# A change to a kernel

A Trainium2 kernel in raw Bass for eight cores. Each change is traced through the code before it is run; then its result is given, and at the end why.

## The inputs

From the reference program:

~~~python
kernel_name = 'mk_recurrent_d1_jaxref_1024_e2ddec'
def setup_inputs(seed: int = 0):
    np.random.seed(seed)
    _w = jnp.asarray
    def _L0_attn_setup():
        import jax, jax.numpy as jnp
        import numpy as np
        D_MODEL = 1024
        N_HEAD = 16
        HEAD_DIM = D_MODEL // N_HEAD
        def _split_heads(x):
            B, L, D = x.shape
            return x.reshape(B, L, N_HEAD, HEAD_DIM).transpose(0, 2, 1, 3)
        key = jax.random.key(seed)
        ks = jax.random.split(key, 11)
        B, L = (1, 2048)
        s = 1.0 / np.sqrt(D_MODEL)
        return {'q': jax.random.normal(ks[0], (B, L, D_MODEL), jnp.float32), 'k': jax.random.normal(ks[1], (B, L, D_MODEL), jnp.float32), 'v': jax.random.normal(ks[2], (B, L, D_MODEL), jnp.float32), 'w_q': jax.random.normal(ks[3], (D_MODEL, D_MODEL), jnp.float32) * s, 'b_q': jax.random.normal(ks[4], (D_MODEL,), jnp.float32) * s, 'w_k': jax.random.normal(ks[5], (D_MODEL, D_MODEL), jnp.float32) * s, 'b_k': jax.random.normal(ks[6], (D_MODEL,), jnp.float32) * s, 'w_v': jax.random.normal(ks[7], (D_MODEL, D_MODEL), jnp.float32) * s, 'b_v': jax.random.normal(ks[8], (D_MODEL,), jnp.float32) * s, 'w_o': jax.random.normal(ks[9], (D_MODEL, D_MODEL), jnp.float32) * s, 'b_o': jax.random.normal(ks[10], (D_MODEL,), jnp.float32) * s}
    _L0_attn_in = _L0_attn_setup()
    def _L0_ffn_setup():
        import jax, jax.numpy as jnp
        import numpy as np
        TOP_K = 8
        CAPACITY = 512
        def _silu(x):
            return x * jax.nn.sigmoid(x)
        key = jax.random.key(seed)
        ks = jax.random.split(key, 7)
        B, S, H, E, I, Is = (2, 1024, 1024, 64, 512, 2048)
        s = 0.05
        return {'hidden_states': jax.random.normal(ks[0], (B, S, H), jnp.float32), 'gate_w': jax.random.normal(ks[1], (H, E), jnp.float32) * s, 'shared_gate_w': jax.random.normal(ks[2], (H, 1), jnp.float32) * s, 'shared_gate_up_w': jax.random.normal(ks[3], (H, 2 * Is), jnp.float32) * s, 'shared_down_w': jax.random.normal(ks[4], (Is, H), jnp.float32) * s, 'expert_gate_up_w': jax.random.normal(ks[5], (E, H, 2 * I), jnp.float32) * s, 'expert_down_w': jax.random.normal(ks[6], (E, I, H), jnp.float32) * s}
    _L0_ffn_in = _L0_ffn_setup()
    _d = {
        "L0_attn_q": _L0_attn_in["q"],
        "L0_attn_k": _L0_attn_in["k"],
        "L0_attn_v": _L0_attn_in["v"],
        "L0_attn_w_q": _L0_attn_in["w_q"],
        "L0_attn_b_q": _L0_attn_in["b_q"],
        "L0_attn_w_k": _L0_attn_in["w_k"],
        "L0_attn_b_k": _L0_attn_in["b_k"],
        "L0_attn_w_v": _L0_attn_in["w_v"],
        "L0_attn_b_v": _L0_attn_in["b_v"],
        "L0_attn_w_o": _L0_attn_in["w_o"],
        "L0_attn_b_o": _L0_attn_in["b_o"],
        "L0_ffn_gate_w": _L0_ffn_in["gate_w"],
        "L0_ffn_shared_gate_w": _L0_ffn_in["shared_gate_w"],
        "L0_ffn_shared_gate_up_w": _L0_ffn_in["shared_gate_up_w"],
        "L0_ffn_shared_down_w": _L0_ffn_in["shared_down_w"],
        "L0_ffn_expert_gate_up_w": _L0_ffn_in["expert_gate_up_w"],
        "L0_ffn_expert_down_w": _L0_ffn_in["expert_down_w"],
    }
    _x0 = _d["L0_attn_q"]
    _d["L0_attn_q"] = jax.random.normal(jax.random.fold_in(jax.random.key(seed), 1), (8, 4096, 1024), dtype=_x0.dtype)
    del _x0
    return _d
~~~

## The kernel

This version passes the check below. Parts that the changes do not touch are left out, as marked.

~~~python
import numpy as np
import ml_dtypes
import concourse.bass as bass
import concourse.mybir as mybir
from concourse.bass import IndirectOffsetOnAxis
from concourse.bass_utils import run_bass_kernel_spmd
F32 = mybir.dt.float32
BF16 = mybir.dt.bfloat16
I32 = mybir.dt.int32
ALU = mybir.AluOpType
AF = mybir.ActivationFunctionType
AXX = mybir.AxisListType.X
D = 1024
T = 32768
TC = 4096
NT = 32
GT = 256
NB = 8
KVL = 2048
NH = 16
# ... lines 21 to 27 stand in the diff
SCRATCH = 16384
EARLY = 12
XW = D // 2 + E
NPB = 6
class Steps:
# ... lines 33 to 37 left out
    def done(self, ins, sem=None):
        sem = self.own if sem is None else sem
        self.counted[sem] = self.counted.get(sem, 0) + 1
        ins.then_inc(sem, 1)
        self.last = (sem, self.counted[sem])
        return self.last
    def settle(self, step=None):
        step = self.last if step is None else step
        if step is not None:
            self.eng.wait_ge(step[0], step[1])
def build_nc():
# ... lines 49 to 68 left out
    d_cm = nc.dram_tensor("cmask", [128, 8], F32, kind="ExternalInput").ap()
    d_am = nc.dram_tensor("amat", [128, 1024], F32, kind="ExternalInput").ap()
    d_out = nc.dram_tensor("out", [TC, D], F32, kind="ExternalOutput").ap()
    d_xn = nc.dram_tensor("xn_scr", [TC + 128, XW], F32, kind="Internal").ap()
    d_xnfm = nc.dram_tensor("xnfm_scr", [D, TC], BF16, kind="Internal").ap()
# ... lines 74 to 80 stand in the diff
    c_id_b = nc.inline_tensor(np.eye(128).astype(ml_dtypes.bfloat16), name="c_id_b")
    c_one_b = nc.inline_tensor(np.ones((128, 128)).astype(ml_dtypes.bfloat16), name="c_one_b")
    c_mean = nc.inline_tensor(np.full((128, 128), 1.0 / D, np.float32), name="c_mean")
    c_tok = nc.inline_tensor((PAY - np.arange(TC)).astype(np.float32).reshape(NT, 128).T.copy(),
                             name="c_tok")
    c_dum = nc.inline_tensor(np.stack([TC + np.arange(128), PAY - TC - np.arange(128)],
                                      axis=1).astype(np.float32), name="c_dum")
# ... lines 88 to 90 left out
        def al(self, name, shape, dtype, align=64):
            itm = {F32: 4, BF16: 2, I32: 4}[dtype]
            per_part = int(np.prod(shape[1:])) * itm
            off = (self.cur + align - 1) // align * align
            self.cur = off + per_part
            return nc.alloc_sbuf_tensor_at(name, list(shape), dtype, offset=off)
    BASE = (nc.sbuf_base + 63) // 64 * 64
    TOP = nc.sbuf_top
    P = Alloc(BASE)
    s_id_f = P.al("s_id_f", [128, 128], F32)
    s_id_b = P.al("s_id_b", [128, 128], BF16)
    s_one_b = P.al("s_one_b", [128, 128], BF16)
# ... lines 103 to 111 left out
    s_dum = P.al("s_dum", [128, 2], F32)
    s_cst = P.al("s_cst", [128, 8], F32)
    s_tokid = P.al("s_tokid", [128, E], I32)
# ... lines 115 to 124 left out
    L_vm = a.al("L_vm", [64, TC], F32)
    s_vm = a.al("s_vm", [64, EARLY // 2 * 128], F32)
    L_a16 = a.al("L_a16", [64, 128], F32)
    L_vld = a.al("L_vld", [128, E], F32)
    L_val = a.al("L_val", [128, E], F32)
    L_tok = a.al("L_tok", [128, E], F32)
# ... lines 131 to 158 left out
    R_v2 = [a.al(f"R_v2{i}", [128, E], F32) for i in range(2)]
# ... lines 160 to 172 stand in the diff
    A_wo = a.al("A_wo", [128, 8 * D], BF16)
    A_brep = a.al("A_brep", [128, D], F32)
# ... lines 175 to 190 stand in the diff
    a = Alloc(G_base)
# ... lines 192 to 234 left out
    pbC = nc.alloc_psum_tensor("pbC", [128, 512], F32)
    pbD = nc.alloc_psum_tensor("pbD", [128, 512], F32)
    pbE = nc.alloc_psum_tensor("pbE", [128, 512], F32)
    pbF = nc.alloc_psum_tensor("pbF", [128, 512], F32)
    pb = [pbA[:, 0:512], pbA[:, 512:1024], pbB[:, 0:512], pbB[:, 512:1024],
          pbC[:], pbD[:]]
# ... lines 241 to 246 left out
    def sem(name):
        if name not in named:
            named[name] = spare.pop() if spare else nc.alloc_semaphore(name)
        return named[name]
# ... lines 251 to 268 left out
    with nc.Block() as block:
        @block.sync
        def _(sp):
# ... lines 272 to 274 left out
            sp.dma_start(out=s_id_f[:], in_=c_id_f.ap()).then_inc(cst_ld, 16)
            sp.dma_start(out=s_id_b[:], in_=c_id_b.ap()).then_inc(cst_ld, 16)
            sp.dma_start(out=s_one_b[:], in_=c_one_b.ap()).then_inc(cst_ld, 16)
            sp.dma_start(out=s_tok[:], in_=c_tok.ap()).then_inc(cst_ld, 16)
            sp.dma_start(out=s_dum[:], in_=c_dum.ap()).then_inc(cst_ld, 16)
# ... lines 280 to 328 left out
    def stage_route(tag, b_lo, b_hi, tiles, vm):
# ... lines 330 to 358 left out
        with nc.Block() as block:
# ... lines 360 to 455 left out
            def _(act):
                for s in range(last + 1):
# ... lines 458 to 463 left out
                    if s < tiles:
# ... lines 465 to 470 left out
                        act.activation(out=s_rstd[:, s:s + 1], in_=R_lnt[s % 2][:], func=AF.Exp,
                                       scale=-0.5).then_inc(rstd, 1)
# ... lines 473 to 479 left out
                    if s >= 3 and s % 2 == 1 and (s - 3) // 2 < ng:
# ... lines 481 to 485 left out
                        act.activation(out=R_ex[g % 2][:], in_=R_uo[g % 2][:], func=AF.Exp,
                                       bias=R_nmx[g % 2][:], scale=s_rstd[:, j:j + 1]).then_inc(ex, 1)
# ... lines 488 to 499 left out
            def _(vector):
                dv = Steps(vector, dv_own)
                for s in range(last + 1):
# ... lines 503 to 546 left out
                    if route and o % 2 == 1:
# ... lines 548 to 558 left out
                        dv.done(vector.tensor_reduce(out=R_uo[q][:],
                                                     in_=R_sel8[:].rearrange("p (r e) -> p e r", r=8),
                                                     axis=AXX, op=ALU.add))
# ... lines 562 to 572 left out
                    if s >= 3 and s % 2 == 1 and (s - 3) // 2 < ng:
# ... lines 574 to 598 left out
                        dv.done(vector.reciprocal(out=R_inv[q][:], in_=R_sum[q][:]))
                        dv.settle()
                        if g >= 2:
                            vector.wait_ge(w_st[q], 16 * (g // 2))
                        dv.done(vector.scalar_tensor_tensor(
# ... lines 604 to 610 stand in the diff
        rem_dv = sem(tag + "_rem_dv")
        rem_pe = sem(tag + "_rem_pe")
        vm_st = sem(tag + "_vm_st")
        with nc.Block() as block:
            if first:
                @block.sync
                def _(sp):
                    sp.wait_ge(rem_dv, 1)
                    sp.dma_start(out=d_vm, in_=vm).then_inc(vm_st, 16)
                    sp.wait_ge(vm_st, 16)
# ... lines 621 to 627 stand in the diff
                              L_one[:], start=True, stop=True).then_inc(rem_pe, 1)
# ... lines 629 to 638 stand in the diff
                if first:
                    dv.settle()
                    dv.done(vector.memset(L_one[:], 1.0))
                    dv.done(vector.tensor_reduce(out=L_rem[:], in_=vm, axis=AXX, op=ALU.max))
                    dv.settle()
# ... lines 644 to 657 stand in the diff
                    dv.settle()
                    dv.done(vector.tensor_scalar(out=L_min[:], in0=L_min[:], scalar1=CAP - 0.5,
                                                 scalar2=None, op0=ALU.is_lt))
                    dv.settle()
# ... lines 662 to 667 left out
    def stage_experts(tag):
# ... lines 669 to 681 left out
        with nc.Block() as block:
            @block.gpsimd
            def _(pool):
                pool.wait_ge(y_zeroed, 16 * (TC // 128 + 1))
                for e in range(E + 3):
                    if e < E:
# ... lines 688 to 691 left out
                        pool.indirect_dma_start(
                            out=C_eb[p][:], out_offset=None, in_=d_xn[:, :],
                            in_offset=IndirectOffsetOnAxis(ap=s_tokid[:, e:e + 1], axis=0)).then_inc(gather[p], 16)
# ... lines 695 to 704 left out
                    if e >= 3:
# ... lines 706 to 709 left out
                        pool.indirect_dma_start(
                            out=d_yacc[:, :],
                            out_offset=IndirectOffsetOnAxis(ap=s_tokid[:, o:o + 1], axis=0),
                            in_=C_ebo[o % 2][:], in_offset=None, compute_op=ALU.add).then_inc(sc[o % 2], 16)
# ... lines 714 to 767 left out
            def _(act):
                for e in range(E):
# ... lines 770 to 772 left out
                    act.copy(out=C_ebt[e % 2][:], in_=pbh[0][0:128, 0:1024]).then_inc(tp_cp, 1)
# ... lines 774 to 778 left out
            def _(vector):
                for e in range(E + 2):
                    if e >= 2:
# ... lines 782 to 789 left out
                        vector.tensor_scalar(out=C_ebo[o % 2][:, 512:1024], in0=pb[3][0:128, 0:512],
                                             scalar1=w, scalar2=None, op0=ALU.mult).then_inc(out_dv, 1)
# ... lines 792 to 797 left out
                    if e < E:
                        vector.wait_ge(si, e + 1)
                        if e >= 2:
                            vector.wait_ge(at_pe, e - 1)
# ... lines 802 to 808 stand in the diff
    x_gu_ld = [sem(f"x_gu_ld{i}") for i in range(2)]
# ... lines 810 to 817 stand in the diff
                       .rearrange("(p a) n -> p a n", p=128)).then_inc(x_gu_ld[e % 2], 16)
# ... lines 819 to 822 left out
    NP = NH // 2
# ... lines 824 to 833 stand in the diff
    v_act = sem("kvq_v_act")
    q_dv = sem("kvq_q_dv")
    q_st = [sem(f"kvq_q_st{i}") for i in range(4)]
    ones_pool = sem("kvq_ones")
    with nc.Block() as block:
        @block.gpsimd
        def _(pool):
            def weights(dst, src, done):
                pool.dma_start(out=dst[:].rearrange("p (c n) -> p c n", c=8),
                               in_=src.rearrange("(p c) n -> p c n", p=128)).then_inc(done, 16)
            weights(A_w[0], d_wk, w_ld[0])
# ... lines 845 to 855 stand in the diff
            for e in range(3):
                expert_rows(pool, e)
# ... lines 858 to 871 stand in the diff
                        m = b * 8 + oc
# ... lines 873 to 880 left out
                sp.wait_ge(q_st[i], 16 * 16)
# ... lines 882 to 892 stand in the diff
                    if m >= 4:
# ... lines 894 to 896 left out
                        elif o < 64:
                            if o % 2:
                                pe.wait_ge(v_dv, (o - 31) // 2)
                            else:
                                pe.wait_ge(v_act, (o - 30) // 2)
                        else:
                            pe.wait_ge(q_dv, o - 63)
                    bank = pb[m % 4]
                    for i in range(8):
# ... lines 906 to 908 left out
                        else:
                            mm = pe.matmul(bank[0:128, 0:512],
                                           src[:, i * 512 + (g // 2) * 128:i * 512 + (g // 2 + 1) * 128],
                                           A_w[1][:, i * D + (g % 2) * 512:i * D + (g % 2 + 1) * 512],
                                           start=(i == 0), stop=(i == 7))
                    mm.then_inc(kvq_pe, 1)
        @block.scalar
# ... lines 916 to 923 stand in the diff
            for m in range(128):
                if m < 32 or m >= 64 or m % 2:
                    vector.wait_ge(kvq_pe, m + 1)
                if m < 32:
                    sl, oc = m // 8, m % 8
                    vector.tensor_scalar(out=A_kh[oc][:, sl * 512:(sl + 1) * 512], in0=pb[m % 4][0:128, 0:512],
                                         scalar1=s_bk[:, oc:oc + 1], scalar2=None, op0=ALU.add).then_inc(k_dv, 1)
# ... lines 931 to 938 stand in the diff
                        vector.wait_ge(q_st[q % 4], 16 * (q // 4))
                    vector.tensor_scalar(out=A_qo[q % 4][:], in0=pb[m % 4][0:128, 0:512],
                                         scalar1=s_bq[:, q % 8:q % 8 + 1], scalar2=None, op0=ALU.add).then_inc(q_dv, 1)
            vector.wait_ge(k_dv, 32)
            vector.wait_ge(v_dv, 16)
    NS = NB * NP
# ... lines 945 to 960 left out
# ... lines 961 to 970 stand in the diff
    s_st = [sem("at_s_st0"), sem("at_s_st1")]
    x_tp = sem("x_tp")
    x_ebt = sem("x_ebt")
    x_gate = sem("x_gate")
    x_up = sem("x_up")
    x_th = sem("x_th")
    x_t1 = sem("x_t1")
    x_act = sem("x_act")
    x_at = sem("x_at")
    x_actT = sem("x_actT")
    x_dn = sem("x_dn")
    x_out = sem("x_out")
    x_add = [sem("x_add0"), sem("x_add1")]
    x_own = sem("x_own")
    fil = [pbE[:], pbF[:]]
    OP0 = 9
    LAST = NS + OP0
    with nc.Block() as block:
        @block.gpsimd
        def _(pool):
            pool.dma_start(out=A_wo[:].rearrange("p (c n) -> p c n", c=8),
                           in_=d_wo.rearrange("(c p) n -> p c n", p=128)).then_inc(wo_ld, 16)
            for e in range(E):
# ... lines 994 to 998 left out
                pool.wait_ge(x_out, 2 * (e + 1))
                if e + 3 < E:
                    expert_rows(pool, e + 3)
                if e:
# ... lines 1003 to 1010 stand in the diff
            for i in range(2):
                pool.wait_ge(x_gu_ld[i], 16 * (E // 2))
                pool.wait_ge(x_dw_ld[i], 16 * (E // 2))
                pool.wait_ge(x_add[i], 16 * (E // 2))
        @block.sync
        def _(sp):
            sp.dma_start(out=A_brep[:], in_=d_bo.broadcast_to([128, D])).then_inc(bo_ld, 16)
            for n in range(2):
                sp.dma_start(out=A_q[n][:], in_=d_qs[n * 128:(n + 1) * 128, :]).then_inc(at_q_ld[n], 16)
            for n in range(LAST + 1):
# ... lines 1021 to 1025 left out
                if n > OP0:
# ... lines 1027 to 1029 left out
                    sp.dma_start(out=d_s[j * 128:(j + 1) * 128, ns * 512:(ns + 1) * 512],
# ... lines 1031 to 1054 stand in the diff
                act.wait_ge(sc_pe, g + 1)
                if g >= NPB:
                    act.wait_ge(av_pe, av_index[((g - NPB) // 16, (g - NPB) % 16)] + 1)
                act.activation(out=A_P[g % NPB][:], in_=(pbA if g % 2 == 0 else pbB)[:, 0:1024], func=AF.Exp,
                               scale=0.125).then_inc(ex_act, 1)
                if g % 16 == 3:
                    e = g // 16
# ... lines 1062 to 1068 stand in the diff
                n, k = g // 16, g % 16
# ... lines 1070 to 1074 left out
                hp = n % NP
                pe.matmul(st[:, 0:512], A_kh[hp][0:64, k * 128:(k + 1) * 128], A_q[n % 3][0:64, :],
                          start=True, stop=True)
                pe.matmul(st[:, 512:1024], A_kh[hp][64:128, k * 128:(k + 1) * 128], A_q[n % 3][64:128, :],
                          start=True, stop=True).then_inc(sc_pe, 1)
            def values(n, k):
                g = 16 * n + k
# ... lines 1082 to 1093 stand in the diff
                m = e - 1 - OP0
                if e:
                    pe.wait_ge(x_t1, e)
                if m >= 0:
                    pe.wait_ge(op_dv, m + 1)
# ... lines 1099 to 1107 stand in the diff
                    pe.wait_ge(x_ebt, e + 1)
                    pe.wait_ge(x_gu_ld[e % 2], 16 * (e // 2 + 1))
# ... lines 1110 to 1116 stand in the diff
            def up(e, i0, i1):
# ... lines 1118 to 1124 stand in the diff
            def act_transposed(e):
# ... lines 1126 to 1132 stand in the diff
                    if ns == 0:
                        pe.wait_ge(x_actT, e + 1)
                        pe.wait_ge(x_dw_ld[e % 2], 16 * (e // 2 + 1))
                    elif e + 1 < E:
                        pe.wait_ge(x_ebt, e + 2)
# ... lines 1138 to 1144 stand in the diff
                    mm.then_inc(x_dn, 1)
            def project(n, i0, i1):
                m = n - OP0
# ... lines 1148 to 1154 stand in the diff
                        pe.wait_ge(x_out, 2 * E)
                    else:
                        pe.wait_ge(op_dv, max(m - 1, 1))
                for i in range(i0, i1):
                    mm = pe.matmul(fil[n % 2], A_ot[b % 2][:, i * 512 + tt * 128:i * 512 + (tt + 1) * 128],
# ... lines 1160 to 1163 left out
            def bias_row(n):
                ns = n - 2
                pe.wait_ge(x_t1, n + 1)
# ... lines 1167 to 1198 left out
        def _(vector):
            dv = Steps(vector, x_own)
# ... lines 1201 to 1223 stand in the diff
                vector.wait_ge(op_pe, m + 1)
                if j:
                    vector.wait_ge(s_st[ns], 16 * j)
                dv.done(vector.tensor_tensor(out=A_s[ns][:], in0=fil[n % 2],
                                             in1=A_brep[:, ns * 512:(ns + 1) * 512], op=ALU.add), op_dv)
            def weigh(e, ns):
                vector.wait_ge(x_dn, 2 * e + ns + 1)
# ... lines 1231 to 1243 stand in the diff
            for n in range(LAST):
                if 1 <= n <= NS:
                    release(n - 1)
                if n < E:
# ... lines 1248 to 1263 stand in the diff
                    ns = n - 2
                    vector.wait_ge(brep_pe, ns + 1)
                    vector.wait_ge(bo_ld, 16)
                    dv.done(vector.tensor_tensor(out=A_brep[:, ns * 512:(ns + 1) * 512], in0=fil[n % 2],
                                                 in1=A_brep[:, ns * 512:(ns + 1) * 512], op=ALU.add), brep_dv)
                if n < E:
# ... lines 1270 to 1280 stand in the diff
            dv.settle()
# ... lines 1282 to 1285 left out
    with nc.Block() as block:
        @block.sync
        def _(sp):
            sp.dma_start(out=A_chk[:], in_=d_den).then_inc(chk_ld, 16)
# ... lines 1290 to 1307 left out
    with nc.If(bad > 0):
        borrow_from(["kvq", "x"])
        with nc.Fori(0, NB) as blk:
# ... lines 1311 to 1325 left out
            with nc.Block() as block:
# ... lines 1327 to 1337 left out
                def _(pe):
                    pe.wait_ge(gd_q, 16)
                    for tt in range(4):
                        for h in range(NH):
# ... lines 1342 to 1351 left out
                            for c in range(2):
                                if 2 * n + c >= 2:
                                    pe.wait_ge(gd_tc, 2 * n + c - 1)
                                for k in range(8):
                                    mm = pe.transpose(pbh[c][0:128, k * 128:(k + 1) * 128],
                                                      G_P[:, (c * 8 + k) * 128:(c * 8 + k + 1) * 128], s_id_b[:])
                                mm.then_inc(gd_tp, 1)
                            pe.wait_ge(gd_tc, 2 * (n + 1))
                            if n:
# ... lines 1361 to 1367 stand in the diff
                        pe.wait_ge(gd_tc, 2 * NH * (tt + 1))
                        for i in range(8):
                            mm = pe.transpose(pbh[0][0:128, i * 128:(i + 1) * 128],
                                              G_o[:, i * 128:(i + 1) * 128], s_id_b[:])
# ... lines 1372 to 1393 left out
                def _(vector):
                    dv = Steps(vector, gd_own)
                    for tt in range(4):
                        for h in range(NH):
# ... lines 1398 to 1400 left out
                            for c in range(4):
                                dv.done(vector.tensor_reduce(out=G_m4[:, c:c + 1], in_=pb[c][0:128, 0:512],
                                                             axis=AXX, op=ALU.max))
# ... lines 1404 to 1444 left out
    with nc.If(left > 0):
# ... lines 1446 to 1448 left out
        with nc.Block() as block:
            @block.sync
            def _(sp):
                sp.dma_start(out=L_vm[:, 0:EARLY // 2 * 128], in_=d_vm).then_inc(left_dv, 16)
# ... lines 1453 to 1460 stand in the diff
    wg_ld = sem("wg_ld")
# ... lines 1462 to 1473 left out
    with nc.Block() as block:
        @block.gpsimd
        def _(pool):
# ... lines 1477 to 1480 left out
            for j in range(NT):
# ... lines 1482 to 1485 left out
                pool.tensor_tensor(out=B_out[p][:], in0=B_ffn[p][:], in1=B_x[p][:],
                                   op=ALU.add).then_inc(s_out, 1)
        @block.sync
        def _(sp):
# ... lines 1490 to 1494 left out
            for j in range(NT):
                p = j % 2
                rows = slice(j * 128, (j + 1) * 128)
                if j >= 2:
                    sp.wait_ge(s_out, j - 1)
                sp.dma_start(out=B_x[p][:], in_=d_x_own[rows, :]).then_inc(row_ld[p], 16)
                sp.dma_start(out=B_s[p][:], in_=d_s[rows, :]).then_inc(row_ld[p], 16)
                sp.dma_start(out=B_y[p][:], in_=d_yacc[rows, :]).then_inc(row_ld[p], 16)
# ... lines 1503 to 1566 left out
        def _(vector):
            for b in range(NB):
                for jj in range(16):
# ... lines 1570 to 1573 left out
                    vector.tensor_tensor(out=B_act[jj][:], in0=B_sh[n % 2][:],
                                         in1=pb[(jj % 2) * 2 + 1][0:128, 0:512], op=ALU.mult).then_inc(s_act, 1)
# ... lines 1576 to 1634 left out
~~~

## The check

Each version is built for the chip and then run in the instruction-level simulator with its race detector on. The run must end, and the outputs must be finite and agree with the reference within bounds. A version can fail by a data race, a semaphore race, a deadlock, NaN or inf, wrong values, a read of memory that it has not written, or a refusal by the build. The simulator fills memory that was never written with NaN and refuses most reads of bytes that still belong to an earlier tile.

## Change 1, to the kernel above

~~~diff
--- before.py
+++ after.py
@@ -21,7 +21,7 @@
 E = 64
 K8 = 8
 CAP = 512
-LCAP = 128
+LCAP = 96
 NCORE = 8
 EPS = 1e-5
 PAY = 65536.0
@@ -74,7 +74,6 @@
     d_yacc = nc.dram_tensor("yacc_scr", [TC + 128, D], F32, kind="Internal").ap()
     d_s = nc.dram_tensor("s_scr", [TC, D], F32, kind="Internal").ap()
     d_den = nc.dram_tensor("den_scr", [2 * NB * 8, 512], F32, kind="Internal").ap()
-    d_rec = nc.dram_tensor("rec_scr", [2 * NB * 8, 512], F32, kind="Internal").ap()
     d_vm = nc.dram_tensor("vm_scr", [64, EARLY // 2 * 128], F32, kind="Internal").ap()
     d_qs = nc.dram_tensor("q_scr", [NB * 1024, 512], BF16, kind="Internal").ap()
     c_id_f = nc.inline_tensor(np.eye(128, dtype=np.float32), name="c_id_f")
@@ -160,13 +159,13 @@
     R_top = a.cur
     a = Alloc(ARENA0)
     A_kh = [a.al(f"A_kh{i}", [128, KVL], BF16) for i in range(8)]
-    A_vh = a.al("A_vh", [128, 16 * NH * 65], BF16)
+    A_vh = a.al("A_vh", [128, 16 * NH // 2 * 192], BF16)
     A_wgu = [a.al(f"A_wgu{p}", [128, 8 * D], BF16) for p in range(2)]
     A_wd = [a.al(f"A_wd{p}", [128, 4 * D], BF16) for p in range(2)]
     A_eb = [a.al(f"A_eb{p}", [128, XW], F32) for p in range(3)]
     A_base = a.cur
     A_w = [a.al(f"A_w{i}", [128, 8 * D], BF16) for i in range(2)]
-    A_src = [a.al(f"A_src{i}", [128, 8 * 512], BF16) for i in range(5)]
+    A_src = [a.al(f"A_src{i}", [128, 8 * 512], BF16) for i in range(4)]
     A_qo = [a.al(f"A_qo{i}", [128, 512], BF16) for i in range(4)]
     A12_top = a.cur
     a = Alloc(A_base)
@@ -175,16 +174,16 @@
     G_base = a.cur
     A_q = [a.al(f"A_q{i}", [128, 512], BF16) for i in range(3)]
     A_P = [a.al(f"A_P{i}", [128, 1024], BF16) for i in range(NPB)]
-    A_un = [a.al(f"A_un{i}", [65, 512], F32) for i in range(2)]
-    A_den = a.al("A_den", [128, 8], F32)
-    A_rec = a.al("A_rec", [64, 1024], F32)
+    A_un = a.al("A_un", [128, 512], F32)
+    A_den = a.al("A_den", [128, 512], F32)
+    A_rec = a.al("A_rec", [128, 512], F32)
     A_ot = [a.al(f"A_ot{i}", [128, 8 * 512], BF16) for i in range(2)]
     A_s = [a.al(f"A_s{i}", [128, 512], F32) for i in range(2)]
-    A_ebt = a.al("A_ebt", [128, D], BF16)
+    A_ebt = a.al("A_ebt", [128, 8 * LCAP], BF16)
     A_th = a.al("A_th", [128, 512], F32)
     A_t1 = a.al("A_t1", [128, 512], F32)
     A_act = a.al("A_act", [128, 512], BF16)
-    A_actT = a.al("A_actT", [128, 512], BF16)
+    A_actT = a.al("A_actT", [128, 4 * LCAP], BF16)
     A_ebo = [a.al(f"A_ebo{p}", [128, D], F32) for p in range(2)]
     A_bvr = a.al("A_bvr", [128, 8 * 128], BF16)
     A3_top = a.cur
@@ -604,7 +603,7 @@
                             out=R_W[q][:], in0=R_exm[q][:], scalar=R_inv[q][:], in1=R_sel[q][:],
                             op0=ALU.mult, op1=ALU.mult), w_dv)
                 dv.settle()
-    def stage_lists(tag, vm, first):
+    def stage_lists(tag, vm, n, first):
         round_dv = sem(tag + "_round_dv")
         lists = sem(tag + "_lists")
         ids_pe = sem(tag + "_ids_pe")
@@ -621,7 +620,7 @@
             @block.tensor
             def _(pe):
                 pe.wait_ge(lists, 1)
-                pe.transpose(pb[4][0:128, 0:64], L_a16[:], s_id_f[0:64, 0:64]).then_inc(ids_pe, 1)
+                pe.transpose(pb[4][0:n, 0:64], L_a16[:, 0:n], s_id_f[0:64, 0:64]).then_inc(ids_pe, 1)
                 if first:
                     pe.wait_ge(rem_dv, 1)
                     pe.matmul(pb[5][0:1, 0:1], L_rem[:],
@@ -629,10 +628,10 @@
             @block.vector
             def _(vector):
                 dv = Steps(vector, round_dv)
-                for rd in range(LCAP // K8):
+                for rd in range(n // K8):
                     dv.settle()
                     dv.done(vector.max(out=L_a16[:, rd * 8:(rd + 1) * 8], in_=vm),
-                            lists if rd == LCAP // K8 - 1 else None)
+                            lists if rd == n // K8 - 1 else None)
                     dv.settle()
                     dv.done(vector.match_replace(out=vm, in_to_replace=L_a16[:, rd * 8:(rd + 1) * 8],
                                                  in_values=vm, imm_value=0.0))
@@ -644,14 +643,14 @@
                     dv.done(vector.tensor_scalar(out=L_rem[:], in0=L_rem[:], scalar1=0.5, scalar2=None,
                                                  op0=ALU.is_gt), rem_dv)
                 vector.wait_ge(ids_pe, 1)
-                dv.done(vector.tensor_scalar(out=L_vld[:], in0=pb[4][0:128, 0:64], scalar1=0.5,
+                dv.done(vector.tensor_scalar(out=L_vld[0:n, :], in0=pb[4][0:n, 0:64], scalar1=0.5,
                                              scalar2=None, op0=ALU.is_gt))
-                dv.done(vector.tensor_scalar(out=L_val[:], in0=pb[4][0:128, 0:64], scalar1=-1.0,
-                                             scalar2=s_dum[:, 1:2], op0=ALU.mult, op1=ALU.add))
+                dv.done(vector.tensor_scalar(out=L_val[0:n, :], in0=pb[4][0:n, 0:64], scalar1=-1.0,
+                                             scalar2=s_dum[0:n, 1:2], op0=ALU.mult, op1=ALU.add))
                 dv.settle()
-                dv.done(vector.tensor_tensor(out=L_tok[:], in0=L_val[:], in1=L_vld[:], op=ALU.mult))
+                dv.done(vector.tensor_tensor(out=L_tok[0:n, :], in0=L_val[0:n, :], in1=L_vld[0:n, :], op=ALU.mult))
                 dv.settle()
-                dv.done(vector.tensor_scalar(out=s_tokid[:], in0=L_tok[:], scalar1=s_dum[:, 0:1],
+                dv.done(vector.tensor_scalar(out=s_tokid[0:n, :], in0=L_tok[0:n, :], scalar1=s_dum[0:n, 0:1],
                                              scalar2=None, op0=ALU.add))
                 if first:
                     dv.done(vector.tensor_reduce(out=L_min[:], in_=s_T[0:1, :], axis=AXX, op=ALU.min))
@@ -802,7 +801,7 @@
                         vector.tensor_tensor(out=C_act[e % 2][:], in0=C_sh[e % 2][:],
                                              in1=pb[1][0:128, 0:512], op=ALU.mult).then_inc(act_dv, 1)
     stage_route("route", 0, EARLY, NT, s_vm)
-    stage_lists("list", s_vm[:], True)
+    stage_lists("list", s_vm[:], LCAP, True)
     egu_rows = d_egu.rearrange("e d n -> (e d) n")
     edw_rows = d_edw.rearrange("e d n -> (e d) n")
     x_rows = [sem(f"x_rows{i}") for i in range(3)]
@@ -810,8 +809,8 @@
     x_dw_ld = [sem(f"x_dw_ld{i}") for i in range(2)]
     def expert_rows(pool, e):
         pool.indirect_dma_start(
-            out=A_eb[e % 3][:], out_offset=None, in_=d_xn[:, :],
-            in_offset=IndirectOffsetOnAxis(ap=s_tokid[:, e:e + 1], axis=0)).then_inc(x_rows[e % 3], 16)
+            out=A_eb[e % 3][0:LCAP, :], out_offset=None, in_=d_xn[:, :],
+            in_offset=IndirectOffsetOnAxis(ap=s_tokid[0:LCAP, e:e + 1], axis=0)).then_inc(x_rows[e % 3], 16)
     def expert_gate_up(pool, e):
         pool.dma_start(out=A_wgu[e % 2][:].rearrange("p (a n) -> p a n", a=8),
                        in_=egu_rows[e * D:(e + 1) * D, :]
@@ -824,10 +823,11 @@
     kfm3 = d_kfm.rearrange("(p c) t -> p c t", p=128)
     vfm3 = d_vfm.rearrange("(p c) t -> p c t", p=128)
     xnfm3 = d_xnfm.rearrange("(c p) t -> p c t", p=128)
-    vh4 = A_vh[:].rearrange("p (k h c) -> p k h c", k=16, c=65)
+    vh5 = A_vh[:].rearrange("p (k h t d) -> p k h t d", k=16, h=8, t=3)
+    vhp = A_vh[:].rearrange("p (k h c) -> p k h c", k=16, h=8)
     w_ld = [sem("kvq_wk_ld"), sem("kvq_wv_ld"), sem("kvq_wq_ld")]
-    src_ld = [sem(f"kvq_src_ld{i}") for i in range(5)]
-    x_src_ld = [sem(f"kvq_x_src_ld{i}") for i in range(5)]
+    src_ld = [sem(f"kvq_src_ld{i}") for i in range(4)]
+    x_src_ld = [sem(f"kvq_x_src_ld{i}") for i in range(4)]
     kvq_pe = sem("kvq_pe")
     k_dv = sem("kvq_k_dv")
     v_dv = sem("kvq_v_dv")
@@ -845,11 +845,11 @@
             for n in range(8):
                 if n == 1:
                     weights(A_w[1], d_wv, w_ld[1])
-                if n >= 5:
-                    pool.wait_ge(kvq_pe, 8 * (n - 4))
+                if n >= 4:
+                    pool.wait_ge(kvq_pe, 8 * (n - 3))
                 src = kfm3[:, :, n * 512:(n + 1) * 512] if n < 4 else vfm3[:, :, (n - 4) * 512:(n - 3) * 512]
-                pool.dma_start(out=A_src[n % 5][:].rearrange("p (c t) -> p c t", c=8),
-                               in_=src).then_inc(src_ld[n % 5], 16)
+                pool.dma_start(out=A_src[n % 4][:].rearrange("p (c t) -> p c t", c=8),
+                               in_=src).then_inc(src_ld[n % 4], 16)
             pool.wait_ge(kvq_pe, 32)
             weights(A_w[0], d_wq, w_ld[2])
             pool.wait_ge(y_zeroed, 16 * (TC // 128 + 1))
@@ -858,14 +858,14 @@
             for e in range(2):
                 expert_gate_up(pool, e)
                 expert_down(pool, e)
-            pool.memset(vh4[:, :, :, 64:65], 1.0).then_inc(ones_pool, 1)
+            pool.memset(vh5[:, :, :, 1, :], 1.0).then_inc(ones_pool, 1)
             pool.wait_ge(ones_pool, 1)
         @block.sync
         def _(sp):
             for n in range(8, 16):
-                sp.wait_ge(kvq_pe, 8 * (n - 4))
-                sp.dma_start(out=A_src[n % 5][:].rearrange("p (c t) -> p c t", c=8),
-                             in_=xnfm3[:, :, (n - 8) * 512:(n - 7) * 512]).then_inc(x_src_ld[n % 5], 16)
+                sp.wait_ge(kvq_pe, 8 * (n - 3))
+                sp.dma_start(out=A_src[n % 4][:].rearrange("p (c t) -> p c t", c=8),
+                             in_=xnfm3[:, :, (n - 8) * 512:(n - 7) * 512]).then_inc(x_src_ld[n % 4], 16)
                 if n >= 9:
                     b = n - 9
                     for oc in range(8):
@@ -882,11 +882,11 @@
         @block.tensor
         def _(pe):
             for n in range(16):
-                src = A_src[n % 5]
+                src = A_src[n % 4]
                 if n < 8:
-                    pe.wait_ge(src_ld[n % 5], 16 * (n // 5 + 1))
+                    pe.wait_ge(src_ld[n % 4], 16 * (n // 4 + 1))
                 else:
-                    pe.wait_ge(x_src_ld[n % 5], 16 * ((n - 8) // 5 + 1))
+                    pe.wait_ge(x_src_ld[n % 4], 16 * ((n - 8) // 4 + 1))
                 pe.wait_ge(w_ld[0 if n < 4 else 1 if n < 8 else 2], 16)
                 for g in range(8):
                     m = n * 8 + g
@@ -916,8 +916,8 @@
         def _(act):
             for m in range(32, 64, 2):
                 act.wait_ge(kvq_pe, m + 1)
-                act.copy(out=vh4[:, (m - 32) // 2, 0:8, 0:64],
-                         in_=pb[m % 4][0:128, 0:512].rearrange("p (h d) -> p h d", h=8)).then_inc(v_act, 1)
+                act.copy(out=vh5[:, (m - 32) // 2, 0:4, 0:3:2, :],
+                         in_=pb[m % 4][0:128, 0:512].rearrange("p (h t d) -> p h t d", h=4, t=2)).then_inc(v_act, 1)
             act.wait_ge(v_act, 16)
         @block.vector
         def _(vector):
@@ -931,8 +931,8 @@
                 elif m < 64:
                     if m % 2 == 0:
                         continue
-                    vector.tensor_copy(out=vh4[:, (m - 32) // 2, 8:16, 0:64],
-                                       in_=pb[m % 4][0:128, 0:512].rearrange("p (h d) -> p h d", h=8)).then_inc(v_dv, 1)
+                    vector.tensor_copy(out=vh5[:, (m - 32) // 2, 4:8, 0:3:2, :],
+                                       in_=pb[m % 4][0:128, 0:512].rearrange("p (h t d) -> p h t d", h=4, t=2)).then_inc(v_dv, 1)
                 else:
                     q = m - 64
                     if q >= 4:
@@ -961,10 +961,7 @@
     av_pe = sem("at_av_pe")
     un_dv = sem("at_un_dv")
     den_st = sem("at_den_st")
-    den_ld = sem("at_den_ld")
     rec_dv = sem("at_rec_dv")
-    rec_st = sem("at_rec_st")
-    rec_ld = sem("at_rec_ld")
     ot_dv = sem("at_ot_dv")
     op_pe = sem("at_op_pe")
     op_dv = sem("at_op_dv")
@@ -1003,8 +1000,8 @@
                     pool.wait_ge(x_add[(e - 1) % 2], 16 * ((e - 1) // 2 + 1))
                 pool.indirect_dma_start(
                     out=d_yacc[:, :],
-                    out_offset=IndirectOffsetOnAxis(ap=s_tokid[:, e:e + 1], axis=0),
-                    in_=A_ebo[e % 2][:], in_offset=None, compute_op=ALU.add).then_inc(x_add[e % 2], 16)
+                    out_offset=IndirectOffsetOnAxis(ap=s_tokid[0:LCAP, e:e + 1], axis=0),
+                    in_=A_ebo[e % 2][0:LCAP, :], in_offset=None, compute_op=ALU.add).then_inc(x_add[e % 2], 16)
             pool.wait_ge(wo_ld, 16)
             for i in range(3):
                 pool.wait_ge(x_rows[i], 16 * len(range(i, E, 3)))
@@ -1031,24 +1028,14 @@
                                  in_=A_s[ns][:]).then_inc(s_st[ns], 16)
                 if 1 <= n <= NS:
                     o = n - 1
-                    sp.wait_ge(un_dv, 2 * (o + 1))
+                    sp.wait_ge(un_dv, 4 * (o + 1))
                     for i in range(2):
                         sp.dma_start(out=d_den[2 * o + i:2 * o + i + 1, :],
-                                     in_=A_un[i][64:65, :]).then_inc(den_st, 16)
-                    sp.wait_ge(den_st, 32 * (o + 1))
-                    sp.dma_start(out=A_den[:], in_=d_den[2 * o:2 * o + 2, :]
-                                 .rearrange("r (a c) -> (r a) c", c=8)).then_inc(den_ld, 16)
-                    sp.wait_ge(rec_dv, o + 1)
-                    sp.dma_start(out=d_rec[2 * o:2 * o + 2, :].rearrange("r (a c) -> (r a) c", c=8),
-                                 in_=A_den[:]).then_inc(rec_st, 16)
-                    sp.wait_ge(rec_st, 16 * (o + 1))
-                    if o:
-                        sp.wait_ge(ot_dv, 2 * o)
-                    sp.dma_start(out=A_rec[:], in_=d_rec[2 * o:2 * o + 2, :]
-                                 .rearrange("(o r) q -> o (r q)", o=1).broadcast_to([64, 1024])).then_inc(rec_ld, 16)
+                                     in_=A_den[64 * i:64 * i + 1, :]).then_inc(den_st, 16)
             m = LAST - OP0
             for i in range(2):
                 sp.wait_ge(s_st[i], 16 * NT)
+            sp.wait_ge(den_st, 32 * NS)
         @block.scalar
         def _(act):
             for g in range(16 * NS):
@@ -1062,7 +1049,7 @@
                     act.wait_ge(x_gate, e + 1)
                     if e:
                         act.wait_ge(x_t1, e)
-                    act.activation(out=A_th[:], in_=fil[e % 2], func=AF.Tanh, scale=0.5).then_inc(x_th, 1)
+                    act.activation(out=A_th[0:LCAP, :], in_=fil[e % 2][0:LCAP, :], func=AF.Tanh, scale=0.5).then_inc(x_th, 1)
         @block.tensor
         def _(pe):
             def scores(g):
@@ -1082,12 +1069,12 @@
                 hp = n % NP
                 pe.wait_ge(ex_act, g + 1)
                 if k == 0 and n:
-                    pe.wait_ge(un_dv, 2 * n - 1)
-                pe.matmul(pbC[0:65, :], vh4[:, k, 2 * hp, :], A_P[g % NPB][:, 0:512],
+                    pe.wait_ge(un_dv, 4 * n - 2)
+                pe.matmul(pbC[:], vhp[:, k, hp, 0:128], A_P[g % NPB][:, 0:512],
                           start=(k == 0), stop=(k == 15))
                 if k == 0 and n:
-                    pe.wait_ge(un_dv, 2 * n)
-                pe.matmul(pbD[0:65, :], vh4[:, k, 2 * hp + 1, :], A_P[g % NPB][:, 512:1024],
+                    pe.wait_ge(un_dv, 4 * n)
+                pe.matmul(pbD[:], vhp[:, k, hp, 64:192], A_P[g % NPB][:, 512:1024],
                           start=(k == 0), stop=(k == 15)).then_inc(av_pe, 1)
             def rows_transposed(e):
                 pe.wait_ge(x_rows[e % 3], 16 * (e // 3 + 1))
@@ -1099,9 +1086,9 @@
                 if 2 <= e - 1 <= 3:
                     pe.wait_ge(brep_dv, e - 2)
                 bank = fil[(e - 1) % 2].bitcast(BF16)
-                rows = A_eb[e % 3][:, 0:D // 2].bitcast(BF16)
+                rows = A_eb[e % 3][0:LCAP, 0:D // 2].bitcast(BF16)
                 for i in range(8):
-                    mm = pe.transpose(bank[:, i * 128:(i + 1) * 128], rows[:, i:D:8], s_id_b[:])
+                    mm = pe.transpose(bank[:, i * LCAP:(i + 1) * LCAP], rows[:, i:D:8], s_id_b[0:LCAP, 0:LCAP])
                 mm.then_inc(x_tp, 1)
             def gate(e, i0, i1):
                 if i0 == 0:
@@ -1110,7 +1097,7 @@
                     if e:
                         pe.wait_ge(x_out, 2 * e - 1)
                 for i in range(i0, i1):
-                    mm = pe.matmul(fil[e % 2], A_ebt[:, i * 128:(i + 1) * 128],
+                    mm = pe.matmul(fil[e % 2][0:LCAP, :], A_ebt[:, i * LCAP:(i + 1) * LCAP],
                                    A_wgu[e % 2][:, i * D:i * D + 512], start=(i == 0), stop=(i == 7))
                 if i1 == 8:
                     mm.then_inc(x_gate, 1)
@@ -1118,7 +1105,7 @@
                 if i0 == 0 and e:
                     pe.wait_ge(x_out, 2 * e)
                 for i in range(i0, i1):
-                    mm = pe.matmul(fil[1 - e % 2], A_ebt[:, i * 128:(i + 1) * 128],
+                    mm = pe.matmul(fil[1 - e % 2][0:LCAP, :], A_ebt[:, i * LCAP:(i + 1) * LCAP],
                                    A_wgu[e % 2][:, i * D + 512:(i + 1) * D], start=(i == 0), stop=(i == 7))
                 if i1 == 8:
                     mm.then_inc(x_up, 1)
@@ -1126,7 +1113,8 @@
                 pe.wait_ge(x_act, e + 1)
                 bank = fil[1 - e % 2].bitcast(BF16)
                 for i in range(4):
-                    mm = pe.transpose(bank[:, i * 128:(i + 1) * 128], A_act[:, i:512:4], s_id_b[:])
+                    mm = pe.transpose(bank[:, i * LCAP:(i + 1) * LCAP], A_act[0:LCAP, i:512:4],
+                                      s_id_b[0:LCAP, 0:LCAP])
                 mm.then_inc(x_at, 1)
             def down(e, ns, i0, i1):
                 if i0 == 0:
@@ -1138,7 +1126,7 @@
                     else:
                         pe.wait_ge(op_dv, e - OP0 + 1)
                 for i in range(i0, i1):
-                    mm = pe.matmul(fil[(1 - e % 2) if ns == 0 else e % 2], A_actT[:, i * 128:(i + 1) * 128],
+                    mm = pe.matmul(fil[(1 - e % 2) if ns == 0 else e % 2][0:LCAP, :], A_actT[:, i * LCAP:(i + 1) * LCAP],
                                    A_wd[e % 2][:, i * D + ns * 512:i * D + (ns + 1) * 512],
                                    start=(i == 0), stop=(i == 3))
                 if i1 == 4:
@@ -1148,7 +1136,7 @@
                 b, tt, ns = m // 8, (m // 2) % 4, m % 2
                 if i0 == 0:
                     if m % 8 == 0:
-                        pe.wait_ge(ot_dv, 2 * NP * (b + 1))
+                        pe.wait_ge(ot_dv, NP * (b + 1))
                     if n < E:
                         pe.wait_ge(x_t1, n + 1)
                     elif n == E:
@@ -1201,23 +1189,22 @@
             def release(n):
                 vector.wait_ge(av_pe, av_index[(n, 15)] + 1)
                 if n:
-                    vector.wait_ge(ot_dv, 2 * n)
+                    vector.wait_ge(ot_dv, n)
                     vector.wait_ge(den_st, 32 * n)
-                dv.done(vector.tensor_copy(out=A_un[0][:], in_=pbC[0:65, :]), un_dv)
-                dv.done(vector.tensor_copy(out=A_un[1][:], in_=pbD[0:65, :]), un_dv)
+                dv.done(vector.tensor_copy(out=A_den[0:64, :], in_=pbC[64:128, :]), un_dv)
+                dv.done(vector.tensor_copy(out=A_un[0:64, :], in_=pbC[0:64, :]), un_dv)
+                dv.done(vector.tensor_copy(out=A_den[64:128, :], in_=pbD[0:64, :]), un_dv)
+                dv.done(vector.tensor_copy(out=A_un[64:128, :], in_=pbD[64:128, :]), un_dv)
             def inverse(n):
-                vector.wait_ge(den_ld, 16 * (n + 1))
-                dv.done(vector.reciprocal(out=A_den[:], in_=A_den[:]), rec_dv)
+                vector.wait_ge(un_dv, 4 * (n + 1))
+                dv.done(vector.reciprocal(out=A_rec[:], in_=A_den[:]), rec_dv)
             def normalise(n):
                 b, hp = n // NP, n % NP
-                vector.wait_ge(rec_ld, 16 * (n + 1))
+                vector.wait_ge(rec_dv, n + 1)
                 if hp == 0 and b >= 2:
                     vector.wait_ge(op_pe, 8 * (b - 1))
-                ot = A_ot[b % 2][:, hp * 512:(hp + 1) * 512]
-                dv.done(vector.tensor_tensor(out=ot[0:64, :], in0=A_un[0][0:64, :], in1=A_rec[:, 0:512],
-                                             op=ALU.mult), ot_dv)
-                dv.done(vector.tensor_tensor(out=ot[64:128, :], in0=A_un[1][0:64, :], in1=A_rec[:, 512:1024],
-                                             op=ALU.mult), ot_dv)
+                dv.done(vector.tensor_tensor(out=A_ot[b % 2][:, hp * 512:(hp + 1) * 512], in0=A_un[:],
+                                             in1=A_rec[:], op=ALU.mult), ot_dv)
             def shift(n):
                 m = n - OP0
                 j, ns = m // 2, m % 2
@@ -1231,13 +1218,14 @@
                 if ns == 0 and e >= 2:
                     vector.wait_ge(x_add[e % 2], 16 * (e // 2))
                 dv.done(vector.tensor_scalar(
-                    out=A_ebo[e % 2][:, ns * 512:(ns + 1) * 512], in0=fil[(1 - e % 2) if ns == 0 else e % 2],
-                    scalar1=A_eb[e % 3][:, D // 2 + e:D // 2 + e + 1], scalar2=None, op0=ALU.mult), x_out)
+                    out=A_ebo[e % 2][0:LCAP, ns * 512:(ns + 1) * 512],
+                    in0=fil[(1 - e % 2) if ns == 0 else e % 2][0:LCAP, :],
+                    scalar1=A_eb[e % 3][0:LCAP, D // 2 + e:D // 2 + e + 1], scalar2=None, op0=ALU.mult), x_out)
             def rows_out(e):
                 vector.wait_ge(x_tp, e + 1)
                 if e:
                     vector.wait_ge(x_up, e)
-                dv.done(vector.tensor_copy(out=A_ebt[:], in_=fil[(e - 1) % 2].bitcast(BF16)), x_ebt)
+                dv.done(vector.tensor_copy(out=A_ebt[:], in_=fil[(e - 1) % 2].bitcast(BF16)[:, 0:8 * LCAP]), x_ebt)
             dv.done(vector.tensor_copy(out=A_bvr[:].rearrange("p (c m) -> p c m", c=8),
                                        in_=s_bvt[:].unsqueeze(2).to_broadcast([128, 8, 128])), bv_dv)
             rows_out(0)
@@ -1248,16 +1236,21 @@
                     vector.wait_ge(x_th, n + 1)
                     if n:
                         dv.settle()
-                    dv.done(vector.scalar_tensor_tensor(out=A_t1[:], in0=A_th[:], scalar=1.0, in1=fil[n % 2],
+                    dv.done(vector.scalar_tensor_tensor(out=A_t1[0:LCAP, :], in0=A_th[0:LCAP, :], scalar=1.0,
+                                                        in1=fil[n % 2][0:LCAP, :],
                                                         op0=ALU.add, op1=ALU.mult), x_t1)
+                if 1 <= n <= NS:
+                    inverse(n - 1)
+                if n < E:
                     vector.wait_ge(x_up, n + 1)
                     if n:
                         vector.wait_ge(x_at, n)
-                    dv.settle()
-                    dv.done(vector.scalar_tensor_tensor(out=A_act[:], in0=A_t1[:], scalar=0.5,
-                                                        in1=fil[1 - n % 2], op0=ALU.mult, op1=ALU.mult), x_act)
+                    vector.wait_ge(x_t1, n + 1)
+                    dv.done(vector.scalar_tensor_tensor(out=A_act[0:LCAP, :], in0=A_t1[0:LCAP, :], scalar=0.5,
+                                                        in1=fil[1 - n % 2][0:LCAP, :], op0=ALU.mult,
+                                                        op1=ALU.mult), x_act)
                 if 1 <= n <= NS:
-                    inverse(n - 1)
+                    normalise(n - 1)
                 if n >= OP0:
                     shift(n)
                 if 2 <= n <= 3:
@@ -1270,11 +1263,9 @@
                     vector.wait_ge(x_at, n + 1)
                     if n:
                         vector.wait_ge(x_dn, 2 * n)
-                    dv.done(vector.tensor_copy(out=A_actT[:], in_=fil[1 - n % 2].bitcast(BF16)[:, 0:512]), x_actT)
+                    dv.done(vector.tensor_copy(out=A_actT[:], in_=fil[1 - n % 2].bitcast(BF16)[:, 0:4 * LCAP]), x_actT)
                     if n + 1 < E:
                         rows_out(n + 1)
-                if 1 <= n <= NS:
-                    normalise(n - 1)
                 if n < E:
                     weigh(n, 0)
                     weigh(n, 1)
@@ -1361,7 +1352,7 @@
                                 pe.wait_ge(gd_o, n)
                             for k in range(16):
                                 mm = pe.matmul(pb[4][0:128, 0:64], G_PT[:, k * 128:(k + 1) * 128],
-                                               vh4[:, k, h, 0:64],
+                                               vh5[:, k, h // 2, h % 2 * 2, :],
                                                start=(k == 0), stop=(k == 15))
                             mm.then_inc(gd_av, 1)
                         pe.wait_ge(gd_o, (tt + 1) * NH)
@@ -1453,8 +1444,8 @@
                 sp.wait_ge(left_dv, 16)
         stage_route("route", EARLY, GT // 4, 0, L_vm)
         clear_stage(["list"])
-        with nc.Fori(0, CAP // LCAP - 1):
-            stage_lists("list", L_vm[:], False)
+        with nc.Fori(0, (CAP - LCAP + 127) // 128):
+            stage_lists("list", L_vm[:], 128, False)
             stage_experts("expert")
             clear_stage(["list", "expert"])
     spare.clear()
~~~

### Trace

1. The hunks in order.
- `LCAP` goes from 128 to 96.
- `d_rec` is removed.
- `A_vh` widens to 16·8·192 elements; `A_src` drops from five slots to four.
- `A_un`, `A_den` and `A_rec` become single [128, 512] F32 tiles; `A_ebt` and `A_actT` shrink with `LCAP`.
- `stage_lists` takes `n` for its partitions and rounds.
- `expert_rows` gathers 96 rows.
- `vh5`/`vhp` replace `vh4`; the source semaphores count modulo 4; the ones memset and the V copies use `vh5`.
- `den_ld`, `rec_st` and `rec_ld` go; `x_add` scatters 96 rows; sync stores denominators from `A_den` only.
- Tanh, transposes, gate, up, down and the expert's DVE steps handle 96 rows.
- The value matmuls fill all of `pbC` and `pbD`; the `un_dv` and `ot_dv` counts change.
- `inverse` and `normalise` move earlier on DVE.
- The fallback reads V through `vh5`; the leftover loop runs (512-96+127)//128 trips of 128.

2. Space, shared part, in bytes per partition from `ARENA0`. `A_kh`: 8·2048·2 = 32768. `A_vh`: 16·16//2·192 = 24576 elements, 49152 (before, 16·16·65·2 = 33280). `A_wgu`: 2·16384 = 32768. `A_wd`: 2·8192 = 16384. `A_eb`: XW = 576, so 3·2304 = 6912. The sum to `A_base` is 137984; before it was 122112. Every size is a multiple of 64, so alignment adds nothing.

3. Projection arena: `A_w` 32768, `A_src` 4·8192 = 32768, `A_qo` 4096, giving 69632. Its top is `ARENA0` + 207616. Five source slots would have given 215808.

4. Attention arena, which also starts at `A_base`: `A_wo` 16384, `A_brep` 4096 (20480); `A_q` 3072 (23552); `A_P` 12288 (35840); `A_un`, `A_den`, `A_rec` 6144 (41984); `A_ot` 16384 (58368); `A_s` 4096 (62464); `A_ebt` 8·96·2 = 1536 (64000); `A_th`, `A_t1` 4096 (68096); `A_act` 1024 (69120); `A_actT` 768 (69888); `A_ebo` 8192 (78080); `A_bvr` 2048 (80128). The top is `ARENA0` + 218112. Before, this arena took 82976 (padding aside), so its top was `ARENA0` + 205088.

5. Does that fit? The Trainium skill's SBUF page gives 224 KiB active per partition and about 208 KiB usable after the 16 KiB descriptor scratch: 229376 - 16384 = 212992. The file's own `SCRATCH = 16384` agrees with that carve-out, though its use is left out. 218112 exceeds 212992 by 5120 even with `ARENA0` at zero, and `P` holds at least `s_id_f` 512, `s_id_b` 256, `s_one_b` 256 and `s_tokid` 256 below the arena. The old top left 7904 bytes for `P`, which is consistent with a passing build. The new top has no room. `TOP = nc.sbuf_top` is printed, but the comparison against it is left out.

6. Could the smaller `A_src` make up for it? It lives in the arena of step 3, which overlaps the attention arena from `A_base`, so it lowers only `A12_top`. The attention top rises by 15872 and falls by only about 2850. The saved 8192 bytes do not reach it. The space finding stands unless the real `TOP` lies above 208 KiB.

7. V layout: per pair, 64 columns of the even head, 64 ones, 64 of the odd head. `vhp[..., 0:128]` puts values in `pbC` 0–63 and sums in 64–127; `vhp[..., 64:192]` puts sums in `pbD` 0–63 and values in 64–127. `release` copies each head's values and sums to the same half of `A_un` and `A_den`: 0–63 for the even head, 64–127 for the odd. Each matmul outputs [128, 512] F32, one bank. The V copies' `0:3:2` picks t = 0 and 2, and the memset writes t = 1. Act covers pairs 0–3 and vector pairs 4–7. All bytes are written before attention.

8. Bank reuse: `release` increments `un_dv` four times, the first two after reads of `pbC`. At n = 1, k = 0 PE waits for 2, then 4 before `pbD`. At n = 63 the counts are 250 and 252. These match the last read of each bank.

9. Semaphore chain on DVE: `inverse(0)` waits `un_dv` 4, `normalise(0)` waits `rec_dv` 1, and `release(1)` waits `ot_dv` 1 and `den_st` 32, so `A_un`, `A_den` and `A_rec` are not overwritten early. Sync waits `un_dv` 4(o+1) and reads rows 0 and 64 of `A_den`; `inverse` only reads that tile. `project` waits `ot_dv` 8(b+1), one increment per pair. At n = 17 `normalise(16)` wants `op_pe` 8, which projection m = 7 at n = 16 supplies. No cycle appears in the printed lines.

10. Four source slots: pool n = 4 waits `kvq_pe` 8 and n = 7 waits 32; sync n = 8 waits 40, when source 4 in slot 0 is consumed, and n = 15 waits 96. PE waits 16·(n//4+1), so n = 7 wants 32 on slot 3; x loads likewise. At n = 9 sync stores query block 0, projected from source 8, whose load is already issued. The counts match.

11. Experts at 96 rows: `s_tokid[0:96]` is written by `stage_lists`, and the gather fills `A_eb[0:96]`. The transposes write 8·96 = 768 bf16 columns, which `rows_out` copies. `A_act[0:96]` gives 4·96 = 384 columns for `A_actT`. Identities are 96×96. `weigh` and the scatter stay within 96 rows. The `A_act` step is now ordered by `x_t1` n+1, which names the producer of `A_t1` directly.

12. Lists: 96/8 = 12 rounds fill `L_a16[:, 0:96]`. The leftover loop makes 543//128 = 4 trips, 512 places, enough for what is left if the left-out capacity mask zeroes the rest. Trips past that would hold padding from `s_dum`.

13. Weighing: the data flow, banks and counts traced above close. The attention arena does not: 218112 bytes plus the persistent tiles against 212992. Allocation happens while the kernel is built, before any instruction runs, so it would be met first. The remaining doubt is the exact `TOP` and the unseen check. The forecast is a refusal by the build for lack of SBUF.

Verdict before the run: the build refuses it (chance of passing: 27 in 100).

### Result

The version was refused by the build.

~~~text
AssertionError: SBUF tensor A_qo2_153 at offset=228672 size=1024 overflows SBUF (229696 > 229376)
  line 1607, in kernel: _NC_CACHE = build_nc()
  line 169, in build_nc: A_qo = [a.al(f"A_qo{i}", [128, 512], BF16) for i in range(4)]
  line 95, in al: return nc.alloc_sbuf_tensor_at(name, list(shape), dtype, offset=off)
~~~

## Trying a fix

Step 5 foresaw a build refusal for SBUF space, and the message confirms it, but at step 3's projection arena and against 229376 rather than 212992. A_qo2 at 228672 puts `ARENA0` at 23104, so the arenas have 206272 bytes: step 3's 207616 and step 4's 218112 both overflow.

~~~diff
--- before.py
+++ after.py
@@ -160,5 +160,5 @@
     a = Alloc(ARENA0)
     A_kh = [a.al(f"A_kh{i}", [128, KVL], BF16) for i in range(8)]
-    A_vh = a.al("A_vh", [128, 16 * NH // 2 * 192], BF16)
+    A_vh = a.al("A_vh", [128, 16 * NH * 64], BF16)
     A_wgu = [a.al(f"A_wgu{p}", [128, 8 * D], BF16) for p in range(2)]
     A_wd = [a.al(f"A_wd{p}", [128, 4 * D], BF16) for p in range(2)]
@@ -824,6 +824,5 @@
     vfm3 = d_vfm.rearrange("(p c) t -> p c t", p=128)
     xnfm3 = d_xnfm.rearrange("(c p) t -> p c t", p=128)
-    vh5 = A_vh[:].rearrange("p (k h t d) -> p k h t d", k=16, h=8, t=3)
-    vhp = A_vh[:].rearrange("p (k h c) -> p k h c", k=16, h=8)
+    vh4 = A_vh[:].rearrange("p (k h d) -> p k h d", k=16, h=16)
     w_ld = [sem("kvq_wk_ld"), sem("kvq_wv_ld"), sem("kvq_wq_ld")]
     src_ld = [sem(f"kvq_src_ld{i}") for i in range(4)]
@@ -859,6 +858,4 @@
                 expert_gate_up(pool, e)
                 expert_down(pool, e)
-            pool.memset(vh5[:, :, :, 1, :], 1.0).then_inc(ones_pool, 1)
-            pool.wait_ge(ones_pool, 1)
         @block.sync
         def _(sp):
@@ -917,6 +914,6 @@
             for m in range(32, 64, 2):
                 act.wait_ge(kvq_pe, m + 1)
-                act.copy(out=vh5[:, (m - 32) // 2, 0:4, 0:3:2, :],
-                         in_=pb[m % 4][0:128, 0:512].rearrange("p (h t d) -> p h t d", h=4, t=2)).then_inc(v_act, 1)
+                act.copy(out=vh4[:, (m - 32) // 2, 0:8, :],
+                         in_=pb[m % 4][0:128, 0:512].rearrange("p (h d) -> p h d", h=8)).then_inc(v_act, 1)
             act.wait_ge(v_act, 16)
         @block.vector
@@ -932,6 +929,6 @@
                     if m % 2 == 0:
                         continue
-                    vector.tensor_copy(out=vh5[:, (m - 32) // 2, 4:8, 0:3:2, :],
-                                       in_=pb[m % 4][0:128, 0:512].rearrange("p (h t d) -> p h t d", h=4, t=2)).then_inc(v_dv, 1)
+                    vector.tensor_copy(out=vh4[:, (m - 32) // 2, 8:16, :],
+                                       in_=pb[m % 4][0:128, 0:512].rearrange("p (h d) -> p h d", h=8)).then_inc(v_dv, 1)
                 else:
                     q = m - 64
@@ -1071,9 +1068,13 @@
                 if k == 0 and n:
                     pe.wait_ge(un_dv, 4 * n - 2)
-                pe.matmul(pbC[:], vhp[:, k, hp, 0:128], A_P[g % NPB][:, 0:512],
+                pe.matmul(pbC[0:64, :], vh4[:, k, 2 * hp, :], A_P[g % NPB][:, 0:512],
+                          start=(k == 0), stop=(k == 15))
+                pe.matmul(pbC[64:128, :], s_one_b[:, 0:64], A_P[g % NPB][:, 0:512],
                           start=(k == 0), stop=(k == 15))
                 if k == 0 and n:
                     pe.wait_ge(un_dv, 4 * n)
-                pe.matmul(pbD[:], vhp[:, k, hp, 64:192], A_P[g % NPB][:, 512:1024],
+                pe.matmul(pbD[0:64, :], s_one_b[:, 0:64], A_P[g % NPB][:, 512:1024],
+                          start=(k == 0), stop=(k == 15))
+                pe.matmul(pbD[64:128, :], vh4[:, k, 2 * hp + 1, :], A_P[g % NPB][:, 512:1024],
                           start=(k == 0), stop=(k == 15)).then_inc(av_pe, 1)
             def rows_transposed(e):
@@ -1353,5 +1354,5 @@
                             for k in range(16):
                                 mm = pe.matmul(pb[4][0:128, 0:64], G_PT[:, k * 128:(k + 1) * 128],
-                                               vh5[:, k, h // 2, h % 2 * 2, :],
+                                               vh4[:, k, h, :],
                                                start=(k == 0), stop=(k == 15))
                             mm.then_inc(gd_av, 1)
~~~

`A_vh` falls from 49152 to 32768 bytes, so the attention arena ends at 224832 and projection at 214336, both below 229376. The ones come from the resident `s_one_b`; values and sums keep their bank halves, in separate quadrants, so each `start` clears only its own. `av_pe` stays on the last matmul. The risks are the column tile starting at partition 64 and any fault that the refusal hid in the unrun 96-row and reordered DVE code. Chance of passing: 77 in 100.

The patched version passed the check.

The pass confirms that both arenas now fit and that the 96-row and reordered code passes the check; the patched version was not run on a chip. The patch cures the fault. It gives up the interleaved ones layout and the two 128-column value matmuls per key block, which become four of 64 columns. It relies on `s_one_b` being loaded by then, whose wait is in left-out lines. Nothing printed shows whether the run entered the fallback under `nc.If(bad > 0)` or the leftover branch, so the pass alone does not vouch for their changed lines. The semaphore `ones_pool` stays allocated without a use of its own.

## Why change 1 failed

The builder refuses a tensor whose end address passes 229376 bytes, the limit in its message and the 224 KiB per partition that the Trainium skill's SBUF page gives. Every arena that starts at `A_base` must fit above the widened `A_vh`. Before the change `A_base` was 145216, so projection ended at 223040 and attention at 228224, the 32 bytes of alignment after the old `A_den` included: only 1152 bytes of room protected these lines, against a rise of 15872.

On a chip. The build refuses this version, so no program exists and nothing reaches a chip.

The trace in hindsight. The forecast was right, and step 5's arena sum decided it, with the wrong arena and limit. The build stopped in the projection arena, whose top from step 3 is 23104 + 207616 = 230720, over by 1344; step 3 never compared it with a limit. The attention arena, allocated later, would have ended at 241216. Steps 5 and 13 compared with 212992, but the builder compares end addresses with 229376. The old top, 228224, is an end address below 229376, which agrees with the passing build. Step 4 sets the padding aside, so its old top of `ARENA0` + 205088 is 32 bytes short. Step 6's "unless the real `TOP` lies above 208 KiB" is no escape either: the enforced limit is above that and the overflow remains. The pass of the patched version bears out the counts of steps 8 to 10 and the 96-row code of steps 11 and 12 for the check. The layout of step 7 was replaced and has not been run.

To carry over. When a change widens a tile below the point where several arenas start, sum every arena from that point in allocation order. A slot saved in one arena gives nothing to the others.
